# A change to a kernel

A Trainium2 kernel in raw Bass. Each change is traced through the code before it is run; then its result is given, and at the end why.

## The inputs

From the reference program:

~~~python
kernel_name = 'mk_decoder_postln_d2_seqx_r4_bc47c2'
~~~

The reference program's inputs, by name, type and shape:

~~~text
x: float32 [8, 100, 256]
ctx_1024: float32 [8, 361, 256]
mask_Bx1xSxS2_ik1: int32 [8, 1, 100, 361]
L0_attn_Wa_w: float32 [64, 256]
L0_attn_Wa_b: float32 [64]
L0_attn_B_w: float32 [64, 256]
L0_attn_C_w: float32 [256, 64]
L0_attn_D_w: float32 [256, 256]
L0_xattn_Wq: float32 [256, 256]
L0_xattn_bq: float32 [256]
L0_xattn_Wk: float32 [256, 256]
L0_xattn_bk: float32 [256]
L0_xattn_Wv: float32 [256, 256]
L0_xattn_bv: float32 [256]
L0_xattn_Wo: float32 [256, 256]
L0_xattn_bo: float32 [256]
L0_ffn_gate_w: float32 [8, 256]
L0_ffn_expert_w: float32 [8, 256, 256]
L0_ffn_expert_b: float32 [8, 256]
L0_ffn_combine_w: float32 [256, 256]
L1_attn_norm_w: float32 [4, 256]
L1_attn_W_in: float32 [4, 1024, 256]
L1_attn_conv_w: float32 [4, 512, 4]
L1_attn_conv_b: float32 [4, 512]
L1_attn_W_x: float32 [4, 96, 512]
L1_attn_W_dt: float32 [4, 512, 64]
L1_attn_b_dt: float32 [4, 512]
L1_attn_A_log: float32 [4, 512, 16]
L1_attn_D: float32 [4, 512]
L1_attn_W_out: float32 [4, 256, 512]
L1_xattn_Wq: float32 [256, 256]
L1_xattn_bq: float32 [256]
L1_xattn_Wk: float32 [256, 256]
L1_xattn_bk: float32 [256]
L1_xattn_Wv: float32 [256, 256]
L1_xattn_bv: float32 [256]
L1_xattn_Wo: float32 [256, 256]
L1_xattn_bo: float32 [256]
L1_ffn_clip_x: float32 [1]
L1_ffn_clip_down: float32 [1]
L1_ffn_w_gate: float32 [704, 256]
L1_ffn_w_up: float32 [704, 256]
L1_ffn_w_down: float32 [256, 704]
~~~

## The kernel

This version passes the check below. Parts that the changes do not touch are left out, as marked.

~~~python
from contextlib import ExitStack
import concourse.bass as bass
from concourse import mybir
ALU = mybir.AluOpType
ACT = mybir.ActivationFunctionType
F32 = mybir.dt.float32
BF16 = mybir.dt.bfloat16
I32 = mybir.dt.int32
AX = mybir.AxisListType
RMAX = bass.bass_isa.ReduceOp.max
B, S, D = 8, 100, 256
SK = 361
# ... lines 13 to 15 left out
NST = 64
H, DK = 16, 16
KC = 3
SKP = KC * P
E, TOP = 8, 2
NL = 4
DI = 512
CD = DI // P
RK, NS, DC = 64, 16, 4
G = 2
GB = B // G
GT = GB * S
I = 704
IC = 8
IP = I // IC
QMAX = 127.0
LN_EPS = 1e-5
CLIP_EPS = 1e-12
MASKED = -1e30
LOWEST = 1e29
ROUND = 12582912.0
SET_EXP_LN = 6
SET_EXP_TANH = 0
SET_SILU = 18
SET_SOFTPLUS = 24
SEGMENT = 4
NQ = NS // SEGMENT
QUAD = 4
QUADS = H // QUAD
LAG_A = 4
RING = 5
UNITS = NQ * CD
LAG_R = 2
BX, HS = 3, 4
DVE_C = (0, 3, 4, 5, 7, 8, 10, 11, 13, 14, 15)
RESET = 1e30
SLOWEST = 1e-27
AT = {
    "K": (0, 1),
    "V0": (2, 3, 4),
    "V": (8, 18, 19),
    "Q": 9,
    "Qc": 9,
    "xo": 14,
    "C": 4,
    "SM": 5,
    "O": 6,
    "N1": 6,
    "N1e": 8,
    "XT": 9,
    "LG": 10,
    "G": 11,
    "E": (10, 11, 12, 13),
    "M": (11, 12, 13, 14),
    "MT": 16,
    "CM": 17,
    "N2": 17,
    "N2e": 20,
    "1k": (3, 4),
    "1K": (0, 4),
    "1V": (5, 10, 12),
    "1m": 2,
    "1x": 3,
    "1xe": 5,
    "1XT": 9,
    "1Q": 14,
    "1R": 3,
    "1S": 0,
    "1C": 4,
    "1O": (8, 5),
    "1N": (9, 6),
    "1A": (17, 9),
    "1FT": (16, 11),
    "pO": 2,
    "aK": 2.5,
    "aV": 3.5,
    "aQ": 4.5,
    "gN": 4,
    "aH": 5.5,
    "aHk": 5.5,
# ... lines 96 to 102 stand in the diff
    "pY1": 10,
    "aY1": 11.0,
    "aS": 11.5,
    "pB": 11,
# ... lines 107 to 113 stand in the diff
    "aYT": (6.0, 10.5, 15.0),
    "pY": (7, 11, 15),
    "vY": (7.0, 11.5, 15.5, 16.5),
}
LAST = {
    "gZ": 3,
    "vX": 6,
    "gX": 7,
    "pK": (7, 8),
    "aK": (8, 9),
    "pV": (9, 10, 11),
    "vV": (10, 11, 12),
    "pXT": 12,
    "aXT": 13,
    "pQ": 14,
    "vQ": 15,
}
AHEAD = {
    "aQ": 97,
    "gN": 99,
    "aH": 100,
    "pT": 101,
    "aT": 101,
    "pX": (105, 106, 107, 108, 135, 135, 142, 146),
    "aC": (111, 111, 112, 112),
    "vC": (112, 113),
    "aS": 115,
    "pB": 119,
    "pD": (121, 122, 123, 124),
    "aD": 134,
    "gD": 137,
    "gB": (140, 143),
    "aU": 141,
    "vU": (142, 145),
}
def wait(eng, sem, value):
    if isinstance(value, int) and value <= 0:
        return
    eng.wait_ge(sem, value)
class Steps:
    def __init__(self, eng, sem):
        self.eng, self.sem, self.n = eng, sem, 0
    def mark(self, ins):
        ins.then_inc(self.sem, 1)
        self.n += 1
    def settle(self):
        self.eng.wait_ge(self.sem, self.n)
class Region:
    def __init__(self, tensor, at=0):
        self.t, self.at = tensor, at
    def take(self, *shape, dtype=F32):
        n = 1
        for s in shape:
            n *= s
        words = n if dtype != BF16 else (n + 1) // 2
        a = self.t[:, self.at:self.at + words]
        self.at += words
        if dtype != F32:
            a = a.bitcast(dtype)
        if len(shape) == 2:
            a = a.rearrange("p (a b) -> p a b", a=shape[0])
        elif len(shape) == 3:
            a = a.rearrange("p (a b c) -> p a b c", a=shape[0], b=shape[1])
        elif len(shape) == 4:
            a = a.rearrange("p (a b c d) -> p a b c d", a=shape[0], b=shape[1], c=shape[2])
        return a
class AttnRows:
    def take_inputs(self, region):
        self.kT = region.take(2, KD, SK)
        self.vv = region.take(2, KC * H, 32)
        self.qm = region.take(2, 2 * KD, S)
        self.ctxT = region.take(2, KD, SK)
    def take_scores(self, region):
        self.es = region.take(2 * QUAD, SKP)
        self.aT = region.take(2, QUAD * KC * S)
        self.cT = region.take(2, 4 * S)
    def take_results(self, region):
        self.zt = region.take(2, D)
        self.x2 = region.take(2, D)
    def take_queries(self, region):
# ... lines 194 to 198 left out
def decoder(nc, inp, out):
    ctx = ExitStack()
    with ctx:
# ... lines 202 to 222 left out
        arena = sb("arena", [P, WORDS])
# ... lines 224 to 363 left out
        class Attn:
# ... lines 365 to 401 left out
            def order(self):
# ... lines 403 to 426 left out
                for g in self.steps:
# ... lines 428 to 438 left out
                    for e in range(2 * CD):
                        if g == AHEAD["pX"][e]:
# ... lines 441 to 455 left out
            def bank(self, b, name):
                if (b, name) not in self.place:
                    return p_bank(ROUNDS - 1, "a" + name)
# ... lines 459 to 463 left out
            def wait_full(self, eng, b, name):
                if (b, name) not in self.place:
                    p_full(eng, ROUNDS - 1, "a" + name)
                else:
                    eng.wait_ge(self.prod_full, self.place[b, name] + 1)
            def wait_free(self, eng, b, name):
                if (b, name) not in self.place:
                    p_free(eng, ROUNDS - 1, "a" + name)
                    return
                k = self.place[b, name]
                if self.layer == 1 and k in (1, 2):
                    out_read_wait(eng, ROUNDS - 1)
                wait(eng, self.prod_free[k % 3], k // 3)
            def wait_read(self, eng, b, name):
                if (b, name) not in self.place:
                    p_read(eng, ROUNDS - 1, "a" + name)
                else:
                    eng.wait_ge(self.prod_free[self.place[b, name] % 3], self.place[b, name] // 3 + 1)
            def freed(self, b, name):
                if (b, name) not in self.place:
                    return p_done(ROUNDS - 1, "a" + name)
# ... lines 485 to 597 left out
        def pe_scores(pe, a, n):
# ... lines 599 to 605 left out
            if a.layer == 1 and n == 0:
                pe.wait_ge(m_scan, 2 * UNITS * ROUNDS)
                wait_c(pe, UNITS * ROUNDS - 1)
# ... lines 609 to 691 left out
        def pe_attn(pe, a, steps):
            for g in steps:
# ... lines 694 to 705 left out
                if a.layer == 0:
# ... lines 707 to 710 left out
                    for e in range(2 * CD):
                        if g == AHEAD["pX"][e]:
# ... lines 713 to 735 left out
        def pe_attn_last(pe, a):
            for n in LAST_QUADS:
                if has_quad(n):
                    pe_scores(pe, a, n)
                if n < 2:
                    pm_out(pe, ROUNDS - 1, n)
# ... lines 742 to 818 left out
        def act_attn(act, a, steps):
            for g in steps:
# ... lines 821 to 831 left out
                if a.layer == 0:
# ... lines 833 to 839 left out
                    for c in range(CD):
                        if g == AHEAD["pX"][CD + c]:
                            am_z(act, 0, 0, c)
                        if g == AHEAD["pX"][c]:
# ... lines 844 to 878 left out
        def act_attn_last(act, a):
            for n in LAST_QUADS:
# ... lines 881 to 888 left out
                for g in quad_steps(n):
                    for h in range(2):
                        if g == AT["1k"][h]:
                            am_keep(act, ROUNDS - 1, 1, h)
# ... lines 893 to 1035 left out
        def dve_max(dve, a, n, i):
            dve.wait_ge(a.s_full, n + 1)
            nc.vector.tensor_reduce(hstat[0:S, n % 2, 0, i:i + 2], ps[0:S, i:i + 2, 0:SK], AX.X, ALU.max,
# ... lines 1039 to 1054 left out
        def dve_gates(dve, a, b, par):
# ... lines 1056 to 1066 left out
            step(nc.vector.tensor_reduce(st[:, 16:24], cmp1[0:S], AX.X, ALU.add))
# ... lines 1068 to 1097 left out
        def query_rows(dve, a, b):
            t = a.x1[0:S, b % 2]
            p_read(dve, ROUNDS - G + b // GB, f"O{b % GB // 2}")
# ... lines 1101 to 1107 left out
        def dve_attn(dve, a, steps):
            V = nc.vector
            for g in steps:
# ... lines 1111 to 1123 left out
                if a.layer == 0:
# ... lines 1125 to 1135 left out
                    for b in fin(g, AT["LG"]):
                        a.wait_full(dve, b, "LG")
                        V.tensor_reduce(stat[0:S, b % 2, 12:13], ps[0:S, a.bank(b, "LG"), 0:E], AX.X, ALU.max,
# ... lines 1139 to 1160 left out
                else:
# ... lines 1162 to 1185 left out
                    for b in ended(g, "1A"):
                        dve.wait_ge(a.x_ready, b + 1)
                        V.tensor_reduce(axm[0:S, b:b + 1], x_tok[:, b, :], AX.X, ALU.max,
# ... lines 1189 to 1192 left out
        m_free = [sem("m_free6"), sem("m_free7")]
# ... lines 1194 to 1200 left out
        m_skip, m_y2, m_zero = sem("m_skip"), sem("m_y2"), sem("m_zero")
# ... lines 1202 to 1204 left out
        ROUNDS = G * NL
        PREP = (["T0", "T1", "X2", "X3", "Y2", "Y3", "X1", "X0", "Y1", "Y0", "DB"] + [f"D{c}" for c in range(CD)]
                + [f"X{e}" for e in range(CD, 2 * CD)])
        ORDER = []
        for r in range(ROUNDS):
            if r:
                ORDER += [(r - 1, "O0"), (r - 1, "O1")]
            if r + 1 < ROUNDS:
                ORDER += [(r + 1, n) for n in PREP]
        ORDER += [(ROUNDS - 1, "a" + n) for n in ("K0", "K1", "V0", "V1", "V2", "XT", "Q0", "Q1")]
        ORDER += [(ROUNDS - 1, "O0"), (ROUNDS - 1, "O1")]
# ... lines 1216 to 1230 left out
        def p_read(eng, m, n):
            if first(m, n):
                attn[0].wait_read(eng, 0, "m" + n)
            else:
                eng.wait_ge(m_free[place[m, n] % 2], place[m, n] // 2 + 1)
# ... lines 1236 to 1239 left out
        def out_read_wait(eng, m):
            p_read(eng, m, "O0")
            p_read(eng, m, "O1")
# ... lines 1243 to 1273 left out
        def sp_rows_out(sp, m, g):
            p_read(sp, m, "DB")
# ... lines 1276 to 1297 left out
        def mam_sync(sp):
# ... lines 1299 to 1305 left out
            for m in range(ROUNDS):
# ... lines 1307 to 1310 left out
                if g == 1 and l + 1 < NL:
                    p_read(sp, m, "X6")
                    p_read(sp, m, "X7")
                    sp_weights(sp, l + 1)
                if m + 1 < ROUNDS:
# ... lines 1316 to 1325 left out
        def pm_in(pe, m, e):
            if e == (2 if m else 0):
                pe.wait_ge(ld_w, 80 * (m // G + 1))
                p_read(pe, m, "T0")
                p_read(pe, m, "T1")
            n = f"X{e}"
# ... lines 1332 to 1336 left out
        def pm_conv(pe, m, c):
            pe.wait_ge(m_taps, CD * (m // G) + TAPS.index(c) + 1)
            n = f"Y{c}"
            p_read(pe, m, f"X{c}")
# ... lines 1341 to 1353 left out
        def pm_dt(pe, m, c):
            if c == 0:
                p_read(pe, m, "DB")
# ... lines 1357 to 1431 left out
        def guest_pool(pool, u):
            a = attn[1]
            if u == LAST["gZ"]:
                pool.wait_ge(m_y2, CD * (ROUNDS - 1))
                nc.gpsimd.memset(a.vv[:, :, :, :], 0.0).then_inc(m_zero, 1)
                p_read(pool, ROUNDS - G, "O0")
# ... lines 1438 to 1458 left out
        def mam_pe(pe):
            for m in range(ROUNDS):
                for u in range(UNITS):
                    for e in range(CD, 2 * CD):
                        if m and u == AT["pX"][e] - UNITS:
# ... lines 1464 to 1467 left out
                    if m + 1 == ROUNDS:
                        guest_pe(pe, u)
                    if m + 1 < ROUNDS:
                        if u == AT["pT"]:
                            pm_turn(pe, m + 1)
                        if u == AT["pX"][2]:
# ... lines 1474 to 1477 left out
                        for e in (1, 0, *range(CD, 2 * CD)):
                            if u == AT["pX"][e]:
# ... lines 1480 to 1491 left out
                    if m + 1 < ROUNDS:
# ... lines 1493 to 1497 left out
            for r in range(LAG_R):
                pm_reduce(pe, UNITS * ROUNDS - LAG_R + r)
# ... lines 1500 to 1510 left out
        def am_raw(act, c):
            n = f"X{c}"
            p_full(act, 0, n)
            nc.scalar.activation(dx[:, c], ps[:, p_bank(0, n), 0:GT], ACT.Copy).then_inc(p_done(0, n), 1)
        def am_tap(act, c):
            p_read(act, 0, f"X{c}")
# ... lines 1517 to 1523 left out
        def am_soft_first(act):
            for c in range(CD):
                p_read(act, 0, f"D{c}")
# ... lines 1527 to 1558 left out
        def am_raw_x(act, m, g, c):
            n = f"X{c}"
# ... lines 1561 to 1575 left out
        def am_turned_sums(act, m, c):
            act.wait_ge(m_red, UNITS * m + NQ * (c + 1))
            if c == 2 and m + 1 < ROUNDS:
                act.wait_ge(m_bcout, 16 * (m + 2))
            nc.scalar.activation(turned_rows(c)[0:S, :], ps[0:S, 4 + c % 2, :], ACT.Copy).then_inc(m_yt, 1)
        def am_z(act, m, g, c):
            n = f"X{CD + c}"
            p_full(act, m, n)
            nc.scalar.activation(sz[g][:, c], ps[:, p_bank(m, n), 0:GT], ACT.Copy).then_inc(p_done(m, n), 1)
        def am_silu(act, m, g):
# ... lines 1586 to 1589 left out
            for names, c in ((("Y2", "Y3"), 2), (("Y1", "Y0"), 0)):
                for n in names:
                    p_read(act, m, n)
                nc.scalar.activation(xc[g][:, c:c + 2], xc[g][:, c:c + 2], ACT.Silu).then_inc(m_xc, 1)
        def am_silu_z(act, m, g):
            for c in range(CD):
                p_read(act, m, f"X{CD + c}")
# ... lines 1597 to 1636 left out
        def mam_act(act):
            table(act, SET_EXP_LN)
            for m in range(ROUNDS):
                for k in range(2 * UNITS):
# ... lines 1641 to 1643 left out
                    if m + 1 == ROUNDS and k % 2:
                        guest_act(act, k // 2)
        def am_between(act, m, at):
# ... lines 1647 to 1651 left out
            for c in range(CD):
                if m and at == AT["aZ"][c] - UNITS:
# ... lines 1654 to 1660 left out
            if m + 1 == ROUNDS:
# ... lines 1662 to 1689 left out
            for c in range(CD):
                if at == AT["aZ"][c]:
# ... lines 1692 to 1737 left out
        def gm_delta(pool, m, g, c):
            if m == 0:
                pool.wait_ge(m_soft, 1)
            else:
                p_read(pool, m, f"D{c}")
# ... lines 1743 to 1763 left out
        def mam_pool(pool):
            pool.wait_ge(attn[0].out_ready, B)
            for m in range(ROUNDS):
                l, g = divmod(m, G)
                for u in range(UNITS):
                    unit = UNITS * m + u
                    if m:
                        for c in range(CD):
                            if u == AT["gD"][c] - UNITS:
                                gm_delta(pool, m, g, c)
                    if m + 1 < ROUNDS:
                        if u == AT["gA"] and g == 1:
                            gm_rates(pool, l + 1)
                        for c in range(CD):
                            if u == AT["gD"][c]:
                                gm_delta(pool, m + 1, 1 - g, c)
                    if m + 1 < ROUNDS and u == AT["gN"]:
                        gm_rstd(pool, m + 1)
                    if unit + 2 < UNITS * ROUNDS:
                        gm_bx(pool, unit + 2)
                    if not on_dve(u):
                        gm_c(pool, unit)
                    if m + 1 == ROUNDS:
                        guest_pool(pool, u)
        def vm_conv_first(dve, c0):
            dve.wait_ge(m_acc, c0 + 2)
            for s in range(1, DC):
                for c in (c0, c0 + 1):
                    a3 = xc[0][:, c].rearrange("p (b t) -> p b t", b=GB)[:, :, s:S]
                    x3 = dx[:, c].rearrange("p (b t) -> p b t", b=GB)[:, :, 0:S - s]
                    k = DC * c + DC - 1 - s
                    ins = nc.vector.scalar_tensor_tensor(a3, x3, cvw[:, k:k + 1], a3, ALU.mult, ALU.add)
                    if s < DC - 1:
                        vstep.mark(ins)
                    else:
                        ins.then_inc(m_conv, 1)
                if s < DC - 1:
                    vstep.settle()
        def vm_first(dve):
            attn[0].wait_read(dve, B - 1, "E3")
            dve.wait_ge(m_bx, 1)
        def vm_half(dve, unit, h):
            nq = unit % NQ
            k = 2 * unit + h
            w = slice(h * 2 * GT, (h + 1) * 2 * GT)
            a = psf[:, half_at(k):half_at(k) + 2 * GT]
            y = hs[:, unit % HS, w]
            dve.wait_ge(m_exp, k + 1)
            if on_dve(unit):
                nc.vector.tensor_tensor_scan(a, a, bx[:, unit % BX, w], 0.0, ALU.mult, ALU.add).then_inc(m_scan, 1)
                dve.wait_ge(m_scan, k + 1)
                wait_c_rows(dve, unit)
                nc.vector.tensor_tensor(y, a, cbc[:, nq, w], ALU.mult).then_inc(m_cmd, 1)
            else:
                nc.vector.tensor_tensor_scan(y, a, bx[:, unit % BX, w], 0.0, ALU.mult, ALU.add).then_inc(m_scan, 1)
        def vm_y(dve, m, c):
            l, g = divmod(m, G)
            if c == 0:
                dve.wait_ge(m_sz, m + 1)
                if m:
                    p_full(dve, m - 1, "O1")
            if c < CD - 1:
                dve.wait_ge(m_yb, (CD - 1) * m + c + 1)
            else:
                dve.wait_ge(m_red, UNITS * m + NQ * CD)
            nc.vector.tensor_tensor(y2[:, c], ps[:, 4 + c % 2, 0:GT], sz[g][:, c], ALU.mult).then_inc(m_y2, 1)
        def mam_dve(dve):
            dve.wait_ge(attn[0].out_ready, B)
            for m in range(ROUNDS):
                for k in range(2 * UNITS):
                    unit, h = UNITS * m + k // 2, k % 2
                    if m or k >= 2:
                        if h == 0:
                            wait(dve, m_red, unit - HS + 1)
                            dve.wait_ge(m_bx, unit + 1)
                        vm_half(dve, unit, h)
                    if m + 1 == ROUNDS and h == 1:
                        guest_dve(dve, k // 2)
                    for c in range(CD):
                        if k / 2 == AT["vY"][c]:
                            vm_y(dve, m, c)
                        if m and k / 2 == AT["vY"][c] - UNITS:
                            vm_y(dve, m - 1, c)
            vm_y(dve, ROUNDS - 1, CD - 1)
        guest_in = sem("guest_in")
        axm = sb("axm", [P, B])
        xo2 = sem("xo2")
# ... lines 1851 to 1856 stand in the diff
            for dst, name in ((wg_f[0:IP], "w_gate"), (wu_f[0:IP], "w_up"), (wd_f, "w_down")):
                sp.dma_start(dst, inp[name]).then_inc(ld_ffn, 16)
            sp.dma_start(clip[:, :], inp["clip"].to_broadcast([P, 2])).then_inc(ld_ffn, 16)
            ctx_rest(sp, a)
            for b in range(B):
                if b < B - 2:
                    sp.wait_ge(f_out, b + 1)
                else:
                    sp.wait_ge(f_ended, b - B + 3)
                sp.dma_start(out[b], fo[0:S, b % 4]).then_inc(f_stored[b % 4], 16)
            for k in range(4):
                sp.wait_ge(f_stored[k], 16 * B // 4)
        def attn1_pe(pe):
            pe_attn_last(pe, attn[1])
        def attn1_act(act):
            act_attn_last(act, attn[1])
        def attn1_pool(pool):
            a = attn[1]
            pool.wait_ge(m_bx, UNITS * ROUNDS)
            nc.gpsimd.memset(a.es[0:S, :, SK:SKP], 0.0).then_inc(m_zero, 1)
            gp_residual(pool, a, 0)
            pool_attn(pool, a)
        def dve_mask(dve, a, b, par):
            dve.wait_ge(a.ctx_in[par], 16 * b + 16 * (2 - par))
            nc.vector.tensor_scalar(a.vm[0:S, par], a.mk[0:S, par], 0.0, MASKED, ALU.is_equal,
                                    ALU.mult).then_inc(a.mask_ready, 1)
        def attn1_dve(dve):
            a = attn[1]
            dve.wait_ge(m_zero, 2)
            dve_attn(dve, a, a.steps)
        clip = sb("clip", [P, 2])
        f_sig, f_wq, f_wt, f_wtc, f_amax, f_amaxed, f_xq = (sem(n) for n in (
            "f_sig", "f_wq", "f_wt", "f_wtc", "f_amax", "f_amaxed", "f_xq"))
        f_turned, f_top, f_xr, f_sg = (sem(n) for n in ("f_turned", "f_top", "f_xr", "f_sg"))
        f_gu, f_sil, f_h, f_r1, f_r2, f_hq = (sem(n) for n in ("f_gu", "f_sil", "f_h", "f_r1", "f_r2", "f_hq"))
        f_diag, f_sdb, f_sdr, f_down, f_z, f_out = (sem(n) for n in ("f_diag", "f_sdb", "f_sdr", "f_down", "f_z", "f_out"))
        f_mean, f_shift, f_root = sem("f_mean"), sem("f_shift"), sem("f_root")
        f_var = sem("f_var")
        f_ended = sem("f_ended")
        f_scaled, f_round, f_clamp = sem("f_scaled"), sem("f_round"), sem("f_clamp")
        f_stored = [sem(f"f_stored{k}") for k in range(4)]
        FU = G * IC
        sg, su = wsc[0:IP, 0:8], wsc[0:IP, 8:16]
        rg, ru = wsc[0:IP, 16:24], wsc[0:IP, 24:32]
        sd, rd = wsc[:, 32:34], wsc[:, 34:36]
        sx, rx, shx, rhx = (wsc[:, k:k + 1] for k in (36, 37, 38, 39))
        amx_in, amx_out = wsc[:, 40:42], wsc[:, 42:44]
        hmx = wsc[0:IP, 44:60]
        unround, top = wsc[:, 60:61], wsc[0:1, 61:63]
        zpair = (back_rows.zt[0:S], back_rows.x1[0:S], back_rows.x2[0:S])
        def pe_ffn_weights(pe):
            for t, (q, name) in enumerate(((wg_q, 1), (wu_q, 2))):
                pe.wait_ge(f_wq, 2 * name)
                for k in range(KD):
                    o = ps[:, 2 * t + k, :].bitcast(BF16)
                    for c in range(IC):
                        last = nc.tensor.transpose(o[:, c * IP:(c + 1) * IP], q[0:IP, c, k * P:(k + 1) * P],
                                                   identb[0:IP, 0:IP])
                    last.then_inc(f_wt, 1)
            pe.wait_ge(f_wq, 6)
            for half in range(2):
                pe.wait_ge(f_wtc, half + 1)
                o = ps[0:IP, half, :].bitcast(BF16)
                for c in range(4):
                    for k in range(KD):
                        last = nc.tensor.transpose(o[:, c * D + k * P:c * D + (k + 1) * P],
                                                   wd_q[:, k, (4 * half + c) * IP:(4 * half + c + 1) * IP],
                                                   identb[:, :])
                last.then_inc(f_wt, 1)
        def pe_peak(pe, k):
            pe.wait_ge(f_amax, k + 1)
            nc.tensor.transpose(ps[0:1, 7, 0:P], amx_in[:, k:k + 1], ident[:, :]).then_inc(f_turned, 1)
            pe.wait_ge(f_top, k + 1)
            mm(ps[:, 7, P:P + 1], ones_row[:, :], top[:, k:k + 1], True, True).then_inc(f_amaxed, 1)
        def pe_unread(n):
            for _ in range(n):
                mm(ps[0:IP, 1, 0:GT], wgT[:, 0, 0:IP], xqT[:, 0, 0:GT], True, True)
        def ffn_pe(pe):
            pe.wait_ge(attn[1].out_ready, B)
            attn[1].wait_read(pe, B - 1, "FT")
# ... lines 1937 to 2022 left out
        def weight_scale(dve, w):
# ... lines 2024 to 2026 left out
            step(nc.vector.tensor_reduce(scale, f, AX.X, ALU.max, apply_absolute_value=True))
# ... lines 2028 to 2046 left out
        def dve_peak(dve, k):
            dve.wait_ge(f_turned, k + 1)
            nc.vector.tensor_reduce(top[:, k:k + 1], ps[0:1, 7, 0:P], AX.X, ALU.max).then_inc(f_top, 1)
# ... lines 2050 to 2054 left out
        def h_peak(dve, n):
            g, c = divmod(n, IC)
            dve.wait_ge(f_h, n + 1)
            vstep.mark(nc.vector.tensor_reduce(hmx[:, n:n + 1], hh[0:IP, c, g * GT:(g + 1) * GT], AX.X, ALU.max,
# ... lines 2059 to 2069 left out
        def ffn_dve(dve):
            V = nc.vector
            dve.wait_ge(attn[1].out_ready, B)
            V.tensor_reduce(amx_in[0:S, 0:1], axm[0:S, :], AX.X, ALU.max).then_inc(f_amax, 1)
# ... lines 2074 to 2094 left out
            V.tensor_reduce(amx_in[0:IP, 1:2], hmx, AX.X, ALU.max).then_inc(f_amax, 1)
# ... lines 2096 to 2241 left out
        def _(dve):
            a = attn[0]
            dve.wait_ge(consts, N_CONST)
            step(nc.vector.tensor_reduce(head_rows[:, :], head8[:, :].rearrange("p (i e) -> p e i", e=2), AX.X, ALU.add))
# ... lines 2246 to 2326 left out
~~~

## The check

Each version is built for the chip and then run in the instruction-level simulator with its race detector on. The run must end, and the outputs must be finite and agree with the reference within bounds. A version can fail by a data race, a semaphore race, a deadlock, NaN or inf, wrong values, a read of memory that it has not written, or a refusal by the build. The simulator fills memory that was never written with NaN and refuses most reads of bytes that still belong to an earlier tile. The race detector takes semaphore waits and drains, with what follows from them, as order. Queue order serves between TensorE's matmuls and transposes, except in the row-tile case below; on another engine it does not order a compute instruction's write after an earlier compute instruction's read, whatever the distance. It also counts as data races, when nothing orders them, two engines on one PSUM bank and 32-partition quadrant, reads included; two matmuls from different row tiles of one tiling mode into one bank and quadrant; and two Pool instructions in which different Q7 cores both read or both write the same 16 partitions, the cores being counted from each operand's start partition. A wait on an engine's compute instruction covers its earlier compute instructions. Most reads of SBUF or PSUM bytes last written under another tensor's name are refused, padding included.

## Change 1, to the kernel above

~~~diff
--- before.py
+++ after.py
@@ -96,7 +96,7 @@
     "pT": 7,
     "aT": 6.5,
     "aG": {2: 7.0, 3: 8.0, 1: 9.0, 0: 10.0},
-    "pX": (9, 9, 8, 8, 15, 15, 16, 16),
+    "pX": (9, 9, 8, 8, 15, 15, 18, 18),
     "aX": 7.5,
     "aY": 8.5,
     "aR": 9.5,
@@ -107,7 +107,7 @@
     "aB": 12.5,
     "pD": (12, 12, 14, 14),
     "aD": (13.5, 14.5),
-    "aZ": (15.5, 15.5, 16.5, 16.5),
+    "aZ": (15.5, 15.5, 17.0, 17.0),
     "aA": 10.0,
     "gA": 15,
     "gD": (14, 15, 19, 21),
@@ -1851,6 +1851,8 @@
         def attn1_sync(sp):
             a = attn[1]
             sp.wait_ge(m_y2, CD * (ROUNDS - 1))
+            for c in (2, 3):
+                p_read(sp, ROUNDS - 1, f"X{CD + c}")
             for b in range(2):
                 load_ctx(sp, a, b, b)
             sp.wait_ge(m_y2, CD * ROUNDS)
~~~

### Trace

1. Inventory, by hunk.
 - Hunk 1: `AT["pX"]` for e=6,7 goes 16 → 18. This moves the PE matmuls for X6/X7 (PSUM ring `m_free`, input projection into z).
 - Hunk 2: `AT["aZ"]` for c=2,3 goes 16.5 → 17.0. This moves `am_z`, which copies the X6/X7 banks to `sz[g]`.
 - Hunk 3: `attn1_sync` gains `p_read(sp, ROUNDS - 1, "X6")` and the same for "X7" before `load_ctx`. No shape or size changes.

2. Are both still issued exactly once? UNITS = 4*4 = 16, ROUNDS = 8. In `mam_pe`, `if m and u == AT["pX"][e] - UNITS` now hits at u=2 for m=1..7. The later `if u == AT["pX"][e]` asks for u=18 and never fires. ACT's `at == AT["aZ"][c] - UNITS` gives 1.0, and `at == 17.0` falls outside a round of 32 half-units. Round 0 takes its X6/X7 from `AHEAD["pX"]` (142, 146), unchanged. Each round has one producer and one reader.

3. Does the bank ring order still match issue order? ORDER puts X4..X7 of round m last in PREP, then (m-1,"O0"), (m-1,"O1"). `pO` is 2, so outputs fall in the same u=2 as X6/X7. The X loop is the first statement under `for u`, and its body comes ahead of whatever else lines 1464 to 1467 hold. X6, X7, O0, O1 stays the issue order on the printed lines. The pm_out call itself in that loop is not printed.

4. Deadlock: ACT at 1.0 waits for PE at u=2. What must PE finish before that? The tail `for r in range(LAG_R)` shows that unit-2 is reduced at each unit, so by the end of u=1 PE has reduced unit 16m-1. That needs exps through k=31 of round m-1, all ahead of ACT's 1.0 in round m. DVE at 0.5 runs `vm_y(m-1, 3)`, waiting `m_red` 16m, also met at u=1. X6 also needs the bank X4 or X5 used, read by `aZ` at 15.5. No cycle shows. O0 then needs X6's read at 1.0, which needs only X6 itself.

5. Can z be wanted too soon? `vm_y` c=0 waits `m_sz` at vY 7.0, six units later. `am_silu_z` waits for X4..X7; its call place is left out, so nothing can be charged against it.

6. Weights and hT: could they be overwritten before the later matmul? SP holds `sp_weights(sp, l + 1)` behind `p_read(sp, m, "X6")` and X7. For m=1 those reads come at 1.0, and PE wants the new weights from u=8. The next transposes are at `pT` 7 and their copies follow, after u=2 on the same PE stream. MATMULs complete in program order per the Trainium skill's TensorE page, so later PE signals cover X6/X7.

7. `sz[g]`: `am_z` of round m overwrites what round m-2 used. Its last `vm_y`, at 0.5 of round m-1, is a full round earlier.

8. The last round. `m_y2` >= 28 needs `m_red` 112, produced at u=1 of round 7. Formerly X6/X7 at u=0 were ahead of that signal; at u=2 they are not. SP's `load_ctx` therefore loses cover, and hunk 3 supplies it: the banks' reads follow the matmuls' completion. These events are already reachable by step 4, and SP reaches them after `mam_sync`.

9. A second user of that same threshold is `guest_pool`: at u=3 it waits `m_y2` 28 and runs `memset(a.vv...)`. Does vv overlay what X6/X7 read? The layout is left out, so suppose it does. Pool, in order, has run u=2, where `on_dve(2)` is false by DVE_C, hence `gm_c(pool, 114)`. That consumes the scan output of unit 114, whose `vm_half` waits `m_exp` of k=228,229. ACT issues those exps after its 1.0 visit, and `am_z` there waited `p_full` on X6 and X7. A wait on an engine's compute instruction covers its earlier compute ones, so the matmuls and copies precede the memset. The body of `gm_c` is left out, but its product needs that scan. Guest work on other engines starts later (`vX` 6, `pK` 7).

10. Semaphores: the new waits are monotone `wait_ge` on `m_free`, with values from `place`; no increment is added. Since O0/O1 of round 6 come after X6/X7 in each bank, later increments on the bank follow them.

11. Weighing: nothing printed breaks. The riskiest access is the Pool memset of `a.vv` against the delayed X6/X7 matmuls, closed by `if not on_dve(u): gm_c(pool, unit)` at u=2 with the ACT order behind it; the SP loads are closed by the added `p_read`. What remains open is hidden code tied to the old instants. The forecast is a pass.

Verdict before the run: it passes the check (chance of passing: 77 in 100).

### Result

The version passed the check.

## Why change 1 passed

A near version failed with a data race:

~~~text
RaceCondition: Single-core race (core 0)
WRITE(arena) without proper synchronization with prior op READ(arena) which is PE instruction #3332, but this WRITE is only synchronized with PE instructions through #3329. The current op is SDMA packets on HWDGE queue of SP (qSPDynamicHW) engines 0,1,2,3,4,5,6,7,8,9,10,11,12,13,14,15 (#141 on engine 0).
Prior Instruction I-4923 :  PE Matmult wait:S[m_free6]>=72 out=[dt.float32@ps_set+3072:[[4096, 128], [1, 400]]] in=[dt.float32@arena_set+39872:[[45400, 128], [1, 400]], dt.float32@arena_set+41568:[[45400, 128], [1, 128]]] start_tensor_calc=True stop_tensor_calc=False tile_size=(128, 128) tile_position=(0, 0) 
[cut]
~~~

From that version to this one:

~~~diff
--- before.py
+++ after.py
@@ -1852,4 +1852,6 @@
             a = attn[1]
             sp.wait_ge(m_y2, CD * (ROUNDS - 1))
+            for c in (2, 3):
+                p_read(sp, ROUNDS - 1, f"X{CD + c}")
             for b in range(2):
                 load_ctx(sp, a, b, b)
~~~

The place most easily broken is SP's prefetch. `pX` 18 puts the round-7 X6 and X7 matmuls at u=2. `sp.wait_ge(m_y2, CD * (ROUNDS - 1))` waits for 28. The last of those increments waits `m_red` 112, which PE reaches at u=1. At the old `pX` 16 these matmuls came at u=0, before that signal in PE's order; now they come after it. The added `p_read(sp, ROUNDS - 1, f"X{CD + c}")` makes SP wait until ACT has copied both banks, and that copy waits on the matmuls.

The near version lacks only this loop. Its message reports an SP-queue DMA that writes `arena` with no order after PE #3332's read of it, since the write is synchronized with PE only through #3329. That Matmult writes `ps_set+3072`, bank 6, and waits `m_free6` 72. The message does not name the tile. If `place` is the plain index in `ORDER`, X7 of round 7 has index 144, which gives bank 6 and wait 72, so it is likely X7's first matmul.

The deciding rule is the check's: a DMA's write must be ordered after another engine's earlier compute read of the same bytes by semaphore waits or drains, with what follows from them. The message confirms the missing order. The Trainium skill's TensorE page has matmuls completing in program order, so a signal from an earlier PE instruction says nothing about a later one.

On a chip. No chip run of this version is shown, and a pass in the simulator leaves that open.

The trace in hindsight. The forecast was right. Step 8 decided it: threshold 28 rests on `m_red` 112 at u=1, X6 and X7 moved to u=2, and the added reads supply the lost cover. The near run confirms this. Step 9, on the Pool memset of `a.vv`, supposes an overlay and rests on the bodies of `gm_c` and the exp loop in `mam_act`, which are left out. Step 3 rests on the unprinted place of `pm_out`, and step 8 on the unprinted call order after `mam_sync`. The pass settles for the simulator the doubts on the memset, bank order, deadlock and `am_silu_z`'s place.

To carry over. When matmuls are moved later in a software pipeline, list every other engine's wait that covered their operand reads only through a later PE signal. Check that each overwrite of those operands now waits on something that follows the moved matmuls.
